# A change to a kernel

A Trainium2 kernel in Tile. Each change is traced through the code before it is run; then its result is given, and at the end why.

## The inputs

The reference program's inputs, by name, type and shape:

~~~text
L0_attn_x: float32 [1, 2048, 512]
L0_attn_Wx: float32 [512, 512]
L0_attn_Ww: float32 [512, 512]
L0_attn_bw: float32 [512]
L0_attn_Wk: float32 [512, 512]
L0_attn_Wv: float32 [512, 512]
L0_attn_Wr: float32 [512, 512]
L0_attn_Wo: float32 [512, 512]
L0_attn_gamma: float32 [512]
L0_attn_beta: float32 [512]
L0_ffn_gate_w: float32 [12, 512]
L0_ffn_w1: float32 [12, 320, 512]
L0_ffn_w2: float32 [12, 512, 320]
L0_ffn_w3: float32 [12, 320, 512]
~~~

## The kernel

This version passes the check below. Parts that the changes do not touch are left out, as marked.

~~~python
from contextlib import ExitStack, nullcontext
import concourse.bass as bass
import concourse.tile as tile
from concourse import mybir
from concourse.masks import make_identity
from concourse._compat import with_exitstack
FP = mybir.dt.float32
I32 = mybir.dt.int32
AF = mybir.ActivationFunctionType
ALU = mybir.AluOpType
AX = mybir.AxisListType
PSUM = bass.MemoryType.PSUM
PE = mybir.EngineType.PE
COMPUTE = {PE, mybir.EngineType.DVE, mybir.EngineType.Activation}
P = 128
C = 512
KT = C // P
HS = 64
L = 64
T_ALL = 2048
TB = 256
NE = 12
FF = 320
BLK = 4
SOON = 2
EARLY = 2
FIXED = 448
SORTED = [448, 384, 384, 384, 384, 384, 320, 320, 320, 256]
NS = len(SORTED)
LATE = 3
OVB = 36
MAXB = T_ALL // P
NCOL = NE * MAXB + 1
WROW = 4 * 2 * FF + 3 * C
EPS = 1e-5
BLOCKS = [1, 2, 4, 8, 16, 32]
NL = 1 + len(BLOCKS)
PAIRS = L + len(BLOCKS) * L // 2
CST, NCST = [], 0
# ... lines 40 to 43 left out
def tile_kernel(ctx: ExitStack, tc: tile.TileContext, x, WxT, Ww, bw, Wk, Wv, Wr, Wo, gamma, beta, gate_wT, wall, same, masks, rev, cst, empty, ids, out):
    nc = tc.nc
    T = x.shape[0]
    NT = T // P
    NB = T // TB
    NCK = TB // L
    NTB = TB // P
    const = ctx.enter_context(tc.tile_pool(name="const", bufs=1))
    resid = ctx.enter_context(tc.tile_pool(name="resid", bufs=1))
    dr = ctx.enter_context(tc.tile_pool(name="dr", bufs=1, space=bass.MemoryType.DRAM))
    xs = resid.tile([P, NT, C], FP, tag="xs", name="xs")
    def load_x(i0, n):
        nc.sync.dma_start(xs[:, i0 : i0 + n, :], x[i0 * P : (i0 + n) * P, :].rearrange("(n p) d -> p n d", p=P))
    ident = const.tile([P, P], FP, tag="ident", name="ident")
    make_identity(nc, ident)
    gam = const.tile([P, KT], FP, tag="gam", name="gam")
    bet = const.tile([P, KT], FP, tag="bet", name="bet")
    nbw = const.tile([P, KT], FP, tag="nbw", name="nbw")
    msk = const.tile([P, NL - 1, L // 2], I32, tag="msk", name="msk")
    eye = const.tile([P, L], FP, tag="eye", name="eye")
    gwT = const.tile([P, KT, NE], FP, tag="gwT", name="gwT")
    revs = const.tile([P, NE], FP, tag="revs", name="revs")
    csts = const.tile([P, NCST], FP, tag="csts", name="csts")
    cc = {n: csts[:, lo : lo + w] for n, lo, w in CST}
    pay = const.tile([P, NT, 2, 2], I32, tag="pay", name="pay")
    sums = const.tile([P, NT + 1, NE], FP, tag="sums", name="sums")
    xd = dr.tile([T, C], FP, tag="xd", name="xd")
    acc = dr.tile([T + BLK * P, C], FP, tag="acc", name="acc")
    places = dr.tile([P * NCOL, 2], I32, tag="places", name="places")
    stash = dr.tile([sum(SORTED[-LATE:-1]), C], FP, tag="stash", name="stash")
# ... lines 74 to 85 left out
    mv = const.tile([P, NT, 2], FP, tag="mv", name="mv")
    rstd = const.tile([P, NT], FP, tag="rstd", name="rstd")
    stat = ctx.enter_context(tc.tile_pool(name="stat", bufs=4))
    def stats(i):
        st = stat.tile([P, 6], FP, tag="st", name="st")
        nc.vector.bn_stats(st, xs[:, i, :])
        nc.vector.bn_aggr(mv[:, i, :], st)
    def root(r, var, n):
        v = stat.tile([P, NT], FP, tag="ve", name="ve")[:, :n]
        t = stat.tile([P, NT], FP, tag="sq", name="sq")[:, :n]
        nc.vector.tensor_scalar_add(v, var, EPS)
        nc.vector.tensor_scalar(t.bitcast(I32), v.bitcast(I32), 1, None, ALU.logical_shift_right)
        nc.vector.tensor_scalar(r.bitcast(I32), t.bitcast(I32), -1.0, float(0x5F375A86), ALU.mult, ALU.add)
        for _ in range(3):
            nc.vector.scalar_tensor_tensor(t, r, -0.5, r, ALU.mult, ALU.mult)
            nc.vector.tensor_mul(t, t, v)
            nc.vector.scalar_tensor_tensor(r, t, 1.5, r, ALU.add, ALU.mult)
    def inv_std(i0, n):
        root(rstd[:, i0 : i0 + n], mv[:, i0 : i0 + n, 1], n)
    def normed(dst, i):
        nc.vector.tensor_scalar(
            dst, xs[:, i, :], mv[:, i, 0:1], rstd[:, i : i + 1], ALU.subtract, ALU.mult
        )
    def load_expert(e):
        w = ewp.tile([P, WROW], FP, tag="w", name="w")
        nc.sync.dma_start(w, wall[e * P : (e + 1) * P, :])
        return w
    with ExitStack() as att:
        aw = att.enter_context(tc.tile_pool(name="aw", bufs=1))
        p2 = att.enter_context(tc.tile_pool(name="p2", bufs=2))
        ps_p = att.enter_context(tc.tile_pool(name="ps_p", bufs=2, space=PSUM))
        ps_a = att.enter_context(tc.tile_pool(name="ps_a", bufs=2, space=PSUM))
        ps_s = att.enter_context(tc.tile_pool(name="ps_s", bufs=1, space=PSUM))
        proj = ctx.enter_context(ExitStack())
        pw = proj.enter_context(tc.tile_pool(name="pw", bufs=1, side="right"))
        wsb = {n: (aw if n == "Wo" else pw).tile([P, KT, C], FP, tag=n, name=n) for n in ("Wa", "Wk", "Wr", "Wv", "Wo")}
        def load_w(queue, to, w):
            queue.dma_start(to, w.rearrange("(k p) n -> p k n", p=P))
        def prepare(b):
            for n in range(NTB):
                stats(b * NTB + n)
            inv_std(b * NTB, NTB)
        def norm(b):
            prepare(b)
            xn = []
            for n in range(NTB):
                t = p2.tile([P, C], FP, tag="xn", name="xn")
                normed(t, b * NTB + n)
                xn.append(t)
            return xn
        taken = []
        def transposed(xn):
            xnT = p2.tile([P, KT, TB], FP, tag="xnT", name="xnT")
            for half in range(KT // 2):
                pool, tag = (ps_p, "psp") if half else (ps_s, "kp")
                ps = pool.tile([P, 2, TB], FP, tag=tag, name="pst")
# ... lines 142 to 158 left out
        def project(w, rhs, take):
            for half in range(KT // 2):
                ps = ps_p.tile([P, 2, TB], FP, tag="psp", name="psp")
# ... lines 162 to 172 left out
        def decays_and_keys(xnT, between=None):
            kT = p2.tile([P, KT, TB], FP, tag="kT", name="kT")
            rT = p2.tile([P, KT, TB], FP, tag="rT", name="rT")
            aT = p2.tile([P, KT, TB], FP, tag="aT", name="aT")
            def take_a(half, ps):
                for j in range(2):
                    m = 2 * half + j
                    nc.scalar.activation(
                        aT[:, m, :], ps[:, j, :], AF.Sigmoid, bias=nbw[:, m : m + 1], scale=-1.0
                    )
            project("Wa", xnT, take_a)
            W = {1: aT.rearrange("p q t -> p (q t)")}
            for B in BLOCKS:
                W[2 * B] = p2.tile([P, KT * TB // (2 * B)], FP, tag=f"W{2 * B}", name=f"W{2 * B}")
# ... lines 187 to 197 left out
        def values(xnT):
            vS = p2.tile([P, NCK, KT, HS], FP, tag="vS", name="vS")
            for n in range(NTB):
                ps = ps_p.tile([P, KT, 2, HS], FP, tag="psp", name="psp")
# ... lines 202 to 214 left out
        def scaled(n, kT, rT, aT, W):
            ts = slice(n * P, (n + 1) * P)
            def decay(B, side):
                w = W[B].rearrange("p (q n) -> p q n", q=KT)[:, :, n * P // B : (n + 1) * P // B]
                w = w.rearrange("p q (i two) -> p q i two", two=2)[:, :, :, side : side + 1]
                return w.to_broadcast([P, KT, P // (2 * B), B])
            qs, ks = {0: rT[:, :, ts]}, {0: kT[:, :, ts], 1: kT[:, :, ts]}
            qs[1] = lvl.tile([P, KT, P], FP, tag="q1", name="q1")
            nc.vector.tensor_mul(qs[1], rT[:, :, ts], aT[:, :, ts])
            for B in BLOCKS:
                q = lvl.tile([P, KT, P], FP, tag=f"q{2 * B}", name=f"q{2 * B}", bufs=3 if 2 * B == L else None)
                k = lvl.tile([P, KT, P], FP, tag=f"k{2 * B}", name=f"k{2 * B}")
# ... lines 227 to 236 left out
        def blocks(ap, B):
            return ap.rearrange("p q (i two b) -> p q i two b", two=2, b=B)
        def levels(n, S, qs, ks, vS, W):
            kp = ps_s.tile([P, 2, KT, HS], FP, tag="kp", name="kp")
# ... lines 241 to 247 left out
            kS = lvl.tile([P, 2, KT, HS], FP, tag="kS", name="kS")
            nc.scalar.copy(kS, kp)
            A = []
            for c in range(2):
                cs = slice(c * L, (c + 1) * L)
                pa = ps_a.tile([P, KT, PAIRS], FP, tag="pa", name="pa")
                for p in range(KT):
                    for l in range(NL):
                        B = BLOCKS[l - 1] if l else 0
# ... lines 257 to 264 left out
                a = lvl.tile([P, KT, L], FP, tag="A", name="A", bufs=4)
# ... lines 266 to 274 left out
            sp = ps_s.tile([P, 2, KT, HS], FP, tag="kp", name="sp")
# ... lines 276 to 283 left out
            for c in range(2):
                new = p2.tile([P, KT, HS], FP, tag="state", name="state", bufs=6)
# ... lines 286 to 290 left out
        def mixed(n, A, states, q, vS):
            yp = ps_s.tile([P, KT, P], FP, tag="yp", name="yp")
            for c in range(2):
                cs = slice(c * L, (c + 1) * L)
                for p in range(KT):
                    for h in range(2):
                        hp = slice(h * HS, (h + 1) * HS)
                        nc.tensor.matmul(yp[hp, p, cs], states[c][hp, p, :], q[hp, p, cs], start=True, stop=False)
                        nc.tensor.matmul(yp[hp, p, cs], vS[hp, 2 * n + c, p, :], A[c][hp, p, :], start=False, stop=True)
            yT = p2.tile([P, KT, P], FP, tag="yT", name="yT")
            nc.scalar.copy(yT, yp)
            return yT
        def residual(i, yT, raw=False):
            ps = ps_p.tile([P, C], FP, tag="psp", name="psp")
            for k in range(KT):
                nc.tensor.matmul(ps, yT[:, k, :], wsb["Wo"][:, k, :], start=(k == 0), stop=(k == KT - 1))
            nc.vector.tensor_add(xs[:, i, :], xs[:, i, :], ps)
            if not raw:
                stats(i)
        laid = []
        class Sorted:
            def __init__(self, i0, n, raw=False):
                self.i0, self.n, self.raw = i0, n, raw
                self.tiles = range(i0, i0 + n)
                if raw:
                    self.transpose()
                    stats(i0)
                inv_std(i0, n)
                for i in self.tiles:
                    normed(xs[:, i, :], i)
                    rows = slice(i * P, (i + 1) * P)
                    nc.sync.dma_start(xd[rows, :], xs[:, i, :])
                    nc.sync.dma_start(acc[rows, :], xs[:, i, :])
            def transpose(self):
                self.xT = []
                for j, i in enumerate(self.tiles):
                    pool, tag = (ps_p, "psp") if j else (ps_s, "kp")
                    ps = pool.tile([P, KT, P], FP, tag=tag, name="pst")
                    for k in range(KT):
                        nc.tensor.transpose(ps[:, k, :], xs[:, i, k * P : (k + 1) * P], ident)
                    xT = rt.tile([P, KT, P], FP, tag="xT", name="xT")
                    nc.scalar.copy(xT, ps)
                    self.xT.append(xT)
            def small(self, tag, *dims):
                return rt.tile([P, *dims], FP, tag=f"{tag}{self.n}", name=tag)
            def score(self):
                n = self.n
                plg = ps_p.tile([P, n, NE], FP, tag="psp", name="lg")
# ... lines 339 to 355 left out
                def wide(ap):
                    return ap.unsqueeze(2).to_broadcast([P, n, NE])
# ... lines 358 to 377 left out
            def place(self):
                n, i0 = self.n, self.i0
                pr = ps_p.tile([P, n, NE], FP, tag="psp", name="pr")
# ... lines 381 to 392 left out
                at = rt.tile([P, 3, 2 * n], I32, tag=f"at{n}", name="at")
# ... lines 394 to 410 left out
        class Soon:
            def __init__(self, i0):
                self.done = ctx.enter_context(ExitStack())
                pool = self.done.enter_context(tc.tile_pool(name="soon", bufs=1, side="right"))
                self.xgT = pool.tile([P, KT, SOON * P], FP, tag="soon_xgT", name="soon_xgT")
                self.h = pool.tile([P, 3, SOON * P], FP, tag="soon_h", name="soon_h")
                self.sg = pool.tile([P, SOON * P], FP, tag="soon_sg", name="soon_sg")
                self.y = pool.tile([P, SOON, C], FP, tag="soon_y", name="soon_y")
                self.pool, self.rows = pool, xd[0 : i0 * P, :]
                self.tab = pool.tile([P, EARLY, SOON, 2], I32, tag="soon_tab", name="soon_tab")
                self.src = pool.tile([P, EARLY, SOON], I32, tag="soon_src", name="soon_src")
                lack = stat.tile([P, NT], FP, tag="ve", name="lack")[:, 0:EARLY]
                self.w = pool.tile([P, WROW], FP, tag="soon_w", name="soon_w")
                nc.sync.dma_start(self.w, wall[0:P, :])
                ps = ps_p.tile([P, NE], FP, tag="psp", name="psl")
# ... lines 426 to 433 left out
            def gather(self, e):
                self.xg = self.pool.tile([P, SOON, C], FP, tag="soon_xg", name="soon_xg")
                for j in range(SOON):
                    nc.gpsimd.indirect_dma_start(
                        self.xg[:, j, :], None, self.rows, bass.IndirectOffsetOnAxis(ap=self.src[:, e, j : j + 1], axis=0)
                    )
            def transpose(self):
                ps = ps_a.tile([P, KT, PAIRS], FP, tag="pa", name="psx")
                for k in range(KT):
                    for j in range(SOON):
                        nc.tensor.transpose(ps[:, k, j * P : (j + 1) * P], self.xg[:, j, k * P : (k + 1) * P], ident)
                half = slice(0, KT // 2), slice(KT // 2, KT)
                nc.scalar.copy(self.xgT[:, half[0], :], ps[:, half[0], :])
                nc.vector.tensor_copy(self.xgT[:, half[1], :], ps[:, half[1], :])
                self.gather(1)
            def product(self, n):
                f, u = n // 2, n % 2
                if not u:
                    self.ps = ps_a.tile([P, KT, PAIRS], FP, tag="pa", name="psg")
# ... lines 453 to 458 left out
                R = FF - 2 * P
# ... lines 460 to 468 left out
            def outputs(self):
                w2 = self.w[:, KT * 2 * FF : WROW].rearrange("p (f d) -> p f d", f=3)
                self.adds = []
                for j in range(SOON):
                    ps = ps_p.tile([P, C], FP, tag="psp", name="pso")
# ... lines 474 to 489 left out
        with ExitStack() as once:
            two = once.enter_context(tc.tile_pool(name="two", bufs=1))
            wxT = two.tile([P, KT, C], FP, tag="wxT", name="wxT")
            ww = two.tile([P, KT, C], FP, tag="ww", name="ww")
# ... lines 494 to 506 left out
            with tc.manual_schedule(engines={PE}):
                ps = [ps_a.tile([P, 2, C], FP, tag="pa", name="psm") for _ in range(KT // 2)]
                ps = [ps[i // 2][:, i % 2, :] for i in range(KT)]
                for k in range(KT):
# ... lines 511 to 514 left out
                    if k == 1:
                        whole = const.tile([P, NE + NS], I32, tag="whole", name="whole")
                        key, whole = whole[:, NE:].bitcast(FP), whole[:, 0:NE]
                        lesser = const.tile([P, NE], FP, tag="lesser", name="lesser")
                        psl = ps_p.tile([P, NE], FP, tag="psp", name="psl")
# ... lines 520 to 526 left out
        lvl = att.enter_context(tc.tile_pool(name="lvl", bufs=2))
        rt = att.enter_context(tc.tile_pool(name="rt", bufs=2))
        state = p2.tile([P, KT, HS], FP, tag="state", name="state", bufs=6)
        nc.vector.memset(state, 0.0)
        with tc.manual_schedule(engines={PE}):
# ... lines 532 to 600 left out
            total = ps_s.tile([P, NE], FP, tag="kp", name="total")
            nc.tensor.matmul(total, cc["ones"], sums[:, NT, :], start=True, stop=True)
            with tc.issue_after(last.placed):
                nc.vector.scalar_tensor_tensor(key, total[:, EARLY:NE], 16.0, revs[:, EARLY:NE], ALU.mult, ALU.add)
                nc.vector.tensor_scalar_add(whole, total, float(P - 1))
            soon.product(4)
            soon.outputs()
    ewp = ctx.enter_context(tc.tile_pool(name="ew", bufs=3))
    tabp = ctx.enter_context(tc.tile_pool(name="tab", bufs=1))
    def small(tag, *dims, dt=FP):
        return tabp.tile([P, *dims], dt, tag=tag, name=tag)
    tab = small("tab", NCOL, 2, dt=I32)
    src = small("src", EARLY * MAXB, dt=I32)
    loaded = nc.sync.dma_start(tab.rearrange("p c w -> p (c w)"), places.rearrange("(p c) w -> p (c w)", p=P))
    which = small("which", NS, NS)
    wix = small("wix", NS, dt=I32)
    with tc.issue_after(last.placed):
        above = small("above", NS, NS)
        order = small("order", NS)
        def over_places(ap):
            return ap.unsqueeze(1).to_broadcast([P, NS, NS])
        def over_experts(ap):
            return ap.unsqueeze(2).to_broadcast([P, NS, NS])
        nc.vector.tensor_tensor(above, over_places(key), over_experts(key), ALU.is_gt)
        nc.vector.tensor_reduce(order, above, AX.X, ALU.add)
        nc.vector.tensor_tensor(which, over_places(order), over_experts(cc["block"][:, 0:NS]), ALU.is_equal)
        nc.vector.tensor_mul(above, which, over_places(cc["first"][:, EARLY:NE]))
        nc.vector.tensor_reduce(order, above, AX.X, ALU.add)
        nc.vector.tensor_scalar(wix, order, 1.0 / MAXB, cc["row"], ALU.mult, ALU.add)
    ids, to, come, share = small("ids", NS, BLK), small("to", NS, BLK, dt=I32), small("come", NS, BLK, dt=I32), small("share", NS, BLK)
    picked, token = small("picked", NS, BLK, NS), small("token", NS, BLK)
    def entries():
        cols = tab[:, EARLY * MAXB : NE * MAXB, :].rearrange("p (e m) w -> p e m w", m=MAXB)[:, :, 0:BLK, :]
        nc.vector.tensor_copy(token, cols[:, :, :, 0])
        for result, part in ((ids, token), (share, cols[:, :, :, 1].bitcast(FP))):
            nc.vector.tensor_mul(
                picked,
                which.unsqueeze(2).to_broadcast([P, NS, BLK, NS]),
                part.rearrange("p e j -> p j e").unsqueeze(1).to_broadcast([P, NS, BLK, NS]),
            )
            nc.vector.tensor_reduce(result, picked, AX.X, ALU.add)
            if result is ids:
                nc.vector.tensor_scalar_min(come, ids, float(T - 1))
                nc.vector.tensor_copy(to, ids)
    def beyond():
        cap, nb, ov, end, step = (small(t, NE) for t in ("cap", "nb", "ov", "end", "step"))
        first, blocks = small("first", NE), small("blocks", NE, dt=I32)
        nc.vector.memset(cap[:, 0:EARLY], float(FIXED))
        nc.vector.tensor_mul(above, which.rearrange("p r e -> p e r"), over_places(cc["caps"]))
        nc.vector.tensor_reduce(cap[:, EARLY:NE], above, AX.X, ALU.add)
        nc.vector.tensor_copy(ov, whole)
        nc.vector.tensor_sub(ov, ov, cap)
        nc.vector.tensor_scalar(ov, ov, float(P - 1), None, ALU.is_gt)
        nc.vector.tensor_scalar(blocks, whole, 7, None, ALU.logical_shift_right)
        nc.vector.tensor_copy(nb, blocks)
        nc.vector.tensor_copy(blocks, cap)
        nc.vector.tensor_scalar(blocks, blocks, 7, None, ALU.logical_shift_right)
        nc.vector.tensor_copy(first, blocks)
        nc.vector.tensor_sub(nb, nb, first)
        nc.vector.tensor_mul(ov, ov, nb)
        nc.vector.tensor_copy(end[:, 0:1], ov[:, 0:1])
        for e in range(1, NE):
            nc.vector.tensor_add(end[:, e : e + 1], end[:, e - 1 : e], ov[:, e : e + 1])
        more = small("more", 2, dt=I32)
        nc.vector.tensor_copy(more[:, 0:1], end[:, NE - 1 : NE])
        nc.vector.tensor_scalar(more[:, 1:2], end[:, NE - 1 : NE], 1.0, None, ALU.min)
        past = small("past", OVB, NE)
        own, beg, at, room, half = (small(t, OVB) for t in ("own", "beg", "at", "room", "half"))
        full, keep = small("full", OVB, dt=I32), small("keep", OVB)
        wrow, prow = small("wrow", OVB, dt=I32), small("prow", OVB, dt=I32)
        ends = end.unsqueeze(1).to_broadcast([P, OVB, NE])
        nc.vector.memset(step, 0.0)
        nc.vector.tensor_sub(step[:, 0 : NE - 1], cap[:, 1:NE], cap[:, 0 : NE - 1])
        nc.vector.tensor_tensor(past, cc["block"].unsqueeze(2).to_broadcast([P, OVB, NE]), ends, ALU.is_ge)
        nc.vector.tensor_reduce(own, past, AX.X, ALU.add)
        weighted = small("weighted", OVB, NE)
        nc.vector.tensor_mul(weighted, past, step.unsqueeze(1).to_broadcast([P, OVB, NE]))
        nc.vector.tensor_reduce(room, weighted, AX.X, ALU.add)
# ... lines 679 to 682 left out
        nc.vector.tensor_scalar(full, full, 7, None, ALU.logical_shift_right)
        nc.vector.tensor_copy(at, full)
        nc.vector.scalar_tensor_tensor(half, at, float(-P), room, ALU.mult, ALU.add)
        nc.vector.tensor_sub(beg, cc["block"], beg)
        nc.vector.tensor_add(at, at, beg)
        nc.vector.scalar_tensor_tensor(at, own, float(MAXB), at, ALU.mult, ALU.add)
        nc.vector.tensor_scalar(at, at, float(NCOL - 1), None, ALU.min)
        nc.vector.tensor_scalar(prow, at, cc["lane"], None, ALU.add)
        nc.vector.tensor_scalar(own, own, float(NE - 1), float(P), ALU.min, ALU.mult)
        nc.vector.tensor_scalar(wrow, own, cc["row"], None, ALU.add)
        nc.vector.tensor_scalar(beg, beg, 0.0, None, ALU.is_equal)
        nc.vector.tensor_scalar(half, half, 1.0, None, ALU.min)
        nc.vector.tensor_mul(half, half, beg)
        nc.vector.tensor_scalar(keep, half, cc["low"], 1.0, ALU.mult, ALU.add)
        return more, wrow, prow, keep
    with ExitStack() as moe:
        xg_ = moe.enter_context(tc.tile_pool(name="xg", bufs=2))
        hp_ = moe.enter_context(tc.tile_pool(name="h", bufs=2))
        sg_ = moe.enter_context(tc.tile_pool(name="sg", bufs=3))
        yp_ = moe.enter_context(tc.tile_pool(name="y", bufs=5))
        ps_o = moe.enter_context(tc.tile_pool(name="ps_o", bufs=2, space=PSUM))
        ps_g = moe.enter_context(tc.tile_pool(name="ps_g", bufs=4, space=PSUM))
        ps_x = moe.enter_context(tc.tile_pool(name="ps_x", bufs=2, space=PSUM))
        R = FF - 2 * P
        queue, done = [], []
        def rows(ap, i, n):
            return ap[i * P : (i + n) * P, :].rearrange("(n p) d -> p n d", p=P)
        def gather(cols):
            xg = xg_.tile([P, BLK, C], FP, tag="xg", name="xg")
            for j, (col, n) in enumerate(cols):
                ins = nc.gpsimd.indirect_dma_start(
                    xg[:n, j, :], None, xd[:, :], bass.IndirectOffsetOnAxis(ap=col[:n], axis=0)
                )
                queue[:] = [ins.ins]
            return xg
        def columns(xg, sizes, xgT, ks):
            N = sum(sizes)
            for k in ks:
                ps = ps_x.tile([P, BLK * P], FP, tag="psx", name="psx")
                for j, n in enumerate(sizes):
                    nc.tensor.transpose(
                        ps[:, j * P : j * P + n], xg[:n, j, k * P : (k + 1) * P], ident[:n, :n]
                    )
                copy = nc.vector.tensor_copy if k % 2 else nc.scalar.copy
                copied = copy(xgT[:, k, 0:N], ps[:, 0:N]).ins
                if k % 2:
                    done[:] = [copied]
        def turned():
            return xg_.tile([P, KT, BLK * P], FP, tag="xgT", name="xgT")
        def gathered(xg, sizes):
            xgT = turned()
            columns(xg, sizes, xgT, range(KT))
            return xgT
        def hidden(w, xgT, N, between=None):
            w13 = w[:, 0 : KT * 2 * FF].rearrange("p (k f) -> p k f", k=KT)
            h = hp_.tile([P, 3, BLK * P], FP, tag="h", name="h")
            def product(c0):
                ps = ps_g.tile([P, BLK * P], FP, tag="psg", name="psg")
                for k in range(KT):
                    nc.tensor.matmul(
                        ps[:, 0:N], w13[:, k, c0 : c0 + P], xgT[:, k, 0:N], start=(k == 0), stop=(k == KT - 1)
                    )
                return ps
            for f in range(3):
                if f < 2:
                    g, u, n = product(2 * f * P)[:, 0:N], product((2 * f + 1) * P)[:, 0:N], P
                else:
                    ps = product(4 * P)
                    g, u, n = ps[0:R, 0:N], ps[R : 2 * R, 0:N], R
                sg = sg_.tile([P, BLK * P], FP, tag="sg", name="sg")
                nc.scalar.activation(sg[:n, 0:N], g, AF.Sigmoid)
                with tc.issue_after(begun[0]) if begun else nullcontext():
                    nc.vector.tensor_mul(sg[:n, 0:N], sg[:n, 0:N], g)
                    done[:] = [nc.vector.tensor_mul(h[:n, f, 0:N], sg[:n, 0:N], u).ins]
                if between is not None:
                    between(f)
            return h
        SYNC = mybir.DependencyInfo(mybir.DependencyClass.Sync, mybir.DependencyReason.DATA)
        earlier = list(soon.adds)
        def products(w, h, cols, together=False):
            w2 = w[:, KT * 2 * FF : WROW].rearrange("p (f d) -> p f d", f=3)
            for j0 in range(0, len(cols), 2 if together else 1):
                some = list(enumerate(cols))[j0 : j0 + (2 if together else 1)]
                ps = [ps_o.tile([P, C], FP, tag="pso", name="pso") for _ in some]
                for f in range(3):
                    n = P if f < 2 else R
                    for (j, (_, _, m)), p in zip(some, ps):
                        nc.tensor.matmul(
                            p[:m], h[:n, f, j * P : j * P + m], w2[:n, f, :], start=(f == 0), stop=(f == 2)
                        )
                for (j, (wg, to, m)), p in zip(some, ps):
                    yield j, p[:m], wg[:m], to[:m]
        def weighted(ps, wg):
            m = ps.shape[0]
            y = yp_.tile([P, C], FP, tag="y", name="y")
            nc.scalar.activation(y[:m], ps, AF.Copy, scale=wg)
            return y[:m]
        def at(ap):
            return bass.IndirectOffsetOnAxis(ap=ap, axis=0)
        def apart(ins, before):
            for n, i in enumerate(ins):
                for other in ins[:n]:
                    tc.declare_no_dep(i, other, reason="rows of different tokens")
                for other in before:
                    tc.add_manual_dep(i, other.name, SYNC, reason="rows of the same tokens")
            before[:] = ins
        def outputs(w, h, cols):
            apart(
                [
                    nc.gpsimd.indirect_dma_start(
                        acc[:, :], at(to), weighted(ps, wg), None, compute_op=ALU.add
                    ).ins
                    for _, ps, wg, to in products(w, h, cols)
                ],
                earlier,
            )
        ORDER = mybir.DependencyInfo(mybir.DependencyClass.NoSync, mybir.DependencyReason.DATA)
        mz, rz, less = small("mz", 8, 2), small("rz", 2, 8), small("less", NT)
        nc.vector.memset(mz, 1.0)
        line = []
        def behind(*ins):
            for i in ins:
                for other in line:
                    tc.add_manual_dep(i, other.name, ORDER, reason="issue order")
                line[:] = [i]
        def rows_of(group):
            rows = []
            for ix, m in group.source:
                t = late_.tile([P, C], FP, tag="ga", name="ga", bufs=8)
                ins = nc.gpsimd.indirect_dma_start(t[:m], None, acc[0:T, :], at(ix[:m])).ins
                for other in earlier:
                    tc.add_manual_dep(ins, other.name, SYNC, reason="rows of the same tokens")
                behind(ins)
                rows.append(t)
            return rows
        def stashed(group, y, j):
            row = stash_row(group, j)
            nc.sync.dma_start(stash[row : row + y.shape[0], :], y)
        def fetched(group, j, z):
            n = groups.index(group) - len(groups) + LATE - 1
            m = z.shape[0]
            behind(
                nc.gpsimd.indirect_dma_start(
                    z, None, stash[0 : first_column[n + 1], :], at(near[:m, n, j : j + 1]),
                    bounds_check=first_column[n + 1] - 1, oob_is_err=False, compute_op=ALU.add,
                ).ins
            )
        def joined(z, ps, wg):
            nc.vector.scalar_tensor_tensor(z, ps, wg, z, ALU.mult, ALU.add)
        def late_stats(zs, n0):
            for n, z in enumerate(zs, n0):
                m = z.shape[0]
                st = stat.tile([P, 6], FP, tag="st", name="st")
                nc.vector.bn_stats(st[:m], z)
                nc.vector.bn_aggr(mz[:m, n, :], st[:m])
        def late_roots(n0, n):
            to = slice(n0, n0 + n)
            root(rz[:, 0, to], mz[:, to, 1], n)
            nc.vector.scalar_tensor_tensor(rz[:, 1, to], mz[:, to, 0], -1.0, rz[:, 0, to], ALU.mult, ALU.mult)
        def layernorm(zs, n0, split=False):
            done = []
            for n, z in enumerate(zs, n0):
                m = z.shape[0]
                o = late_.tile([P, C], FP, tag="o", name="o", bufs=6)[:m]
                if split and n % 2:
                    nc.vector.tensor_scalar(o, z, mz[:m, n, 0:1], rz[:m, 0, n : n + 1], ALU.subtract, ALU.mult)
                else:
                    nc.scalar.activation(o, z, AF.Identity, bias=rz[:m, 1, n : n + 1], scale=rz[:m, 0, n : n + 1])
                done.append(o)
            return done
        put = []
        def placed(done, cols):
            for o, to in zip(done, cols):
                ins = nc.gpsimd.indirect_dma_start(
                    out[:, :], at(to[: o.shape[0]]), o, None, bounds_check=T - 1, oob_is_err=False
                ).ins
                for other in put:
                    tc.declare_no_dep(ins, other, reason="rows of different tokens")
                put.append(ins)
                behind(ins)
        def blocks(n):
            return [(j, min(P, n - j * P)) for j in range((n + P - 1) // P)]
        class Group:
            def __init__(self, cols, expert=None, nth=None):
                self.expert, self.nth = expert, nth
                self.sizes = [n for _, n in cols]
                self.N = sum(self.sizes)
                self.source, self.place = [], []
                for j, n in cols:
                    if nth is not None:
                        what = come[:, nth, j : j + 1], share[:, nth, j : j + 1], to[:, nth, j : j + 1]
                    elif j < SOON:
                        entry = soon.tab[:, expert, j, :]
                        what = soon.src[:, expert, j : j + 1], entry[:, 1:2].bitcast(FP), entry[:, 0:1]
                    else:
                        entry, col = tab[:, expert * MAXB + j, :], expert * MAXB + j
                        what = src[:, col : col + 1], entry[:, 1:2].bitcast(FP), entry[:, 0:1]
                    self.source.append((what[0], n))
                    self.place.append((what[1], what[2], n))
        def load_row(ix):
            w = ewp.tile([P, WROW], FP, tag="w", name="w")
            nc.gpsimd.indirect_dma_start(w, None, wall[:, :], bass.IndirectOffsetOnAxis(ap=ix, axis=0))
            return w
        groups = [Group(blocks(FIXED)[:SOON], expert=1), Group(blocks(FIXED)[SOON:], expert=1)]
        groups.append(Group(blocks(FIXED)[SOON:], expert=0))
        groups += [Group(blocks(n), nth=r) for r, n in enumerate(SORTED)]
        weights = {(0, None): soon.w, (1, None): load_expert(1)}
        def load_sorted(r, after=(), kind=SYNC):
            if r < NS:
                weights[None, r] = w = ewp.tile([P, WROW], FP, tag="w", name="w")
                row = nc.values_load(
                    wix[0:1, r : r + 1], engines=(mybir.EngineType.SP,), min_val=0, max_val=(NE - 1) * P
                )
                ins = nc.sync.dma_start(w, wall[bass.ds(row, P), :]).ins
                for other in after:
                    tc.add_manual_dep(ins, other.name, kind, reason="rows that are needed first")
        final = small("final", LATE, BLK, dt=I32)
        near = small("near", LATE - 1, BLK, dt=I32)
        first_column = [sum(g.N for g in groups[len(groups) - LATE : len(groups) - LATE + n]) for n in range(LATE + 1)]
        def stash_row(group, j):
            return first_column[groups.index(group) - len(groups) + LATE] + j * P
        def owners():
            wide = first_column[LATE]
            seen, row, same = small("seen", wide), small("numb", wide), small("same", wide)
            flag, found, none = small("flag", 1), small("found", 1), small("none", 1)
            line_ = small("line", P)
            ps = ps_x.tile([P, BLK * P], FP, tag="psx", name="psi")
            diag = tabp.tile([P, P], FP, tag="diag", name="diag", bufs=2)
            nc.vector.tensor_scalar(diag, ident, cc["row"], None, ALU.mult)
            nc.tensor.matmul(ps[:, 0:P], cc["ones"], diag, start=True, stop=True)
            nc.scalar.copy(line_, ps[:, 0:P])
            for n in range(LATE):
                group, nth = groups[n - LATE], NS - LATE + n
                ps = ps_x.tile([P, BLK * P], FP, tag="psx", name="psi")
                for j, m in enumerate(group.sizes):
                    diag = tabp.tile([P, P], FP, tag="diag", name="diag", bufs=2)
                    nc.vector.tensor_scalar(diag, ident, ids[:, nth, j : j + 1], None, ALU.mult)
                    nc.tensor.matmul(ps[:, j * P : j * P + m], cc["ones"], diag[:, 0:m], start=True, stop=True)
                    c = first_column[n] + j * P
                    nc.vector.tensor_scalar_add(row[:, c : c + m], line_[:, 0:m], float(stash_row(group, j) + 1))
                nc.scalar.copy(seen[:, first_column[n] : first_column[n + 1]], ps[:, 0 : group.N])
            for n in range(LATE):
                lo, hi = first_column[n], first_column[n + 1]
                for j in range(len(groups[n - LATE].sizes)):
                    mine = ids[:, NS - LATE + n, j : j + 1]
                    if n < LATE - 1:
                        nc.vector.tensor_scalar(same[:, hi:wide], seen[:, hi:wide], mine, None, ALU.is_equal)
                        nc.vector.tensor_reduce(flag, same[:, hi:wide], AX.X, ALU.max)
                        nc.vector.scalar_tensor_tensor(
                            final[:, n, j : j + 1], flag, float(2 * T), mine, ALU.mult, ALU.add
                        )
                    else:
                        nc.vector.tensor_copy(final[:, n, j : j + 1], mine)
                    if n:
                        nc.vector.scalar_tensor_tensor(
                            same[:, 0:lo], seen[:, 0:lo], mine, row[:, 0:lo], ALU.is_equal, ALU.mult
                        )
                        nc.vector.tensor_reduce(found, same[:, 0:lo], AX.X, ALU.max)
                        nc.vector.tensor_scalar(none, found, 0.0, float(2 * T), ALU.is_equal, ALU.mult)
                        nc.vector.scalar_tensor_tensor(
                            near[:, n - 1, j : j + 1], found, -1.0, none, ALU.add, ALU.add
                        )
        xgT = gathered(soon.xg, groups[0].sizes)
        with tc.issue_after(done[0]):
            begun = [nc.vector.tensor_scalar_min(src, tab[:, 0 : EARLY * MAXB, 0], float(T - 1)).ins]
        pending = None
        for g, group in enumerate(groups[:-LATE]):
            nxt = gather(groups[g + 1].source)
            if g == 1:
                with tc.issue_after(loaded.ins):
                    load_sorted(0, queue)
                    load_sorted(1, queue)
            w = weights[group.expert, group.nth]
            h = hidden(w, xgT, group.N)
            if g == 0:
                with tc.issue_after(done[0]):
                    entries()
            if g == 2:
                with tc.issue_after(done[0]):
                    more, wrow, prow, keep = beyond()
            if g == 3:
                owners()
            xgT = gathered(nxt, groups[g + 1].sizes)
            if pending is not None:
                outputs(*pending)
            pending = (w, h, group.place)
            if g >= 3:
                load_sorted(g - 1)
        soon.done.close()
        late_ = moe.enter_context(tc.tile_pool(name="late", bufs=1, side="right"))
        a, b, c = groups[-LATE:]
        w_a = weights[None, a.nth]
        def hidden_and_turned(w, xgT, group, xg, ahead):
            to = turned()
            def between(f):
                if f == 1:
                    columns(xg, ahead.sizes, to, range(KT // 2))
            h = hidden(w, xgT, group.N, between)
            columns(xg, ahead.sizes, to, range(KT // 2, KT))
            return h, to
        with tc.manual_schedule(engines=COMPUTE):
# ... lines 984 to 987 left out
            nxt = gather(c.source)
            z_a, z_b, z_c = ([t[:m] for t, m in zip(rows_of(g), g.sizes)] for g in (a, b, c))
            for i in range(0, NT, 2):
                ins = nc.sync.dma_start(xs[:, i : i + 2, :], rows(acc, i, 2)).ins
            load_sorted(NS - 1, [ins], ORDER)
            w_b = weights[None, b.nth]
            h_b, xgT = hidden_and_turned(w_b, xgT, b, nxt, c)
            done_stats = 0
            def tokens(n):
                nonlocal done_stats
                for i in range(done_stats, min(done_stats + n, NT)):
                    stats(i)
                done_stats += n
            tokens(4)
            for j, ps, wg, _ in products(w_a, h_a, a.place):
                y = weighted(ps, wg)
                stashed(a, y, j)
                behind(nc.gpsimd.tensor_add(z_a[j], y, z_a[j]).ins)
            tokens(8)
            late_stats(z_a[:2], 0)
            tokens(2)
            for j, ps, wg, _ in products(w_b, h_b, b.place):
                stashed(b, weighted(ps, wg), j)
                if j == 1:
                    late_stats(z_a[2:], 2)
                    tokens(2)
                if j == 2:
                    inv_std(0, NT)
                    nc.vector.scalar_tensor_tensor(less, mv[:, :, 0], -1.0, rstd, ALU.mult, ALU.mult)
                joined(z_b[j], ps, wg)
                fetched(b, j, z_b[j])
            for j, z in enumerate(z_c):
                fetched(c, j, z)
            def last_norm(i):
                if i % 3 == 2:
                    normed(xs[:, i, :], i)
                else:
                    nc.scalar.activation(
                        xs[:, i, :], xs[:, i, :], AF.Identity, bias=less[:, i : i + 1], scale=rstd[:, i : i + 1]
                    )
                if i % 2:
                    nc.sync.dma_start(rows(out, i - 1, 2), xs[:, i - 1 : i + 1, :])
            def between(f):
                for i in range(6 * f, min(6 * f + 6, NT)):
                    last_norm(i)
            w_c = weights[None, c.nth]
            h_c = hidden(w_c, xgT, c.N, between)
            late_roots(0, len(z_a))
            o = layernorm(z_a, 0)
            n = len(o)
            late_stats(z_b, n)
            late_roots(n, len(z_b))
            for j, ps, wg, _ in products(w_c, h_c, c.place, together=True):
                joined(z_c[j], ps, wg)
                late_stats(z_c[j : j + 1], n + len(z_b) + j)
            o += layernorm(z_b, n)
            n = len(o)
            late_roots(n, len(z_c))
            o += layernorm(z_c, n, split=True)
            late = list(zip(z_a + z_b + z_c, [final[:, g, j : j + 1] for g in range(LATE) for j in range(len(groups[g - LATE].sizes))]))
            placed(o, [col for _, col in late])
        begun.clear()
        n_more = nc.values_load(more[0:1, 0:1], min_val=0, max_val=OVB)
        n_some = nc.values_load(more[0:1, 1:2], min_val=0, max_val=1)
        with tc.For_i(0, n_some, 1):
            for z, col in late:
                nc.gpsimd.indirect_dma_start(
                    acc[:, :], at(col[: z.shape[0]]), z, None, bounds_check=T - 1, oob_is_err=False
                )
        with tc.For_i(0, n_more, 1) as o:
            ix = xg_.tile([P, 3], I32, tag="ix", name="ix")
            entry = xg_.tile([P, 2], I32, tag="entry", name="entry")
            kept = xg_.tile([P, 2], FP, tag="kept", name="kept")
            nc.vector.tensor_copy(ix[:, 0:1], wrow[:, bass.ds(o, 1)])
            nc.vector.tensor_copy(ix[:, 1:2], prow[:, bass.ds(o, 1)])
            nc.vector.tensor_copy(kept[:, 0:1], keep[:, bass.ds(o, 1)])
            nc.gpsimd.indirect_dma_start(entry, None, places[:, :], bass.IndirectOffsetOnAxis(ap=ix[:, 1:2], axis=0))
            nc.vector.tensor_scalar_min(ix[:, 2:3], entry[:, 0:1], float(T - 1))
            nc.vector.tensor_mul(kept[:, 1:2], kept[:, 0:1], entry[:, 1:2].bitcast(FP))
            w = load_row(ix[:, 0:1])
            xgT = gathered(gather([(ix[:, 2:3], P)]), [P])
            for known in (earlier, line, put):
                known.clear()
            block = Group([], expert=1)
            block.source = [(ix[:, 2:3], P)]
            zs = rows_of(block)
            for _, ps, wg, to_ in products(w, hidden(w, xgT, P), [(kept[:, 1:2], entry[:, 0:1], P)]):
                joined(zs[0], ps, wg)
                nc.gpsimd.indirect_dma_start(acc[:, :], at(to_), zs[0], None)
            late_stats(zs, 0)
            late_roots(0, 1)
            placed(layernorm(zs, 0), [entry[:, 0:1]])
def kernel(**inputs):
    import numpy as np
    import concourse.bacc as bacc
    from concourse.bass_utils import run_bass_kernel_spmd
    a = {k: np.asarray(v) for k, v in inputs.items()}
    B, T, D = a["L0_attn_x"].shape
    def columns(v):
        return v.reshape(KT, P).T
    s, t = np.arange(L)[:, None], np.arange(L)[None, :]
    same = np.tile((s == t).astype(np.float32), (2, 1))
    which = [((t // n == s // n + 1) & (s // n % 2 == 0))[:, np.arange(L) // n % 2 == 1] for n in BLOCKS]
    mask = np.tile(np.stack(which, 1).astype(np.int32), (2, 1, 1))
# ... lines 1092 to 1102 left out
    cst = {
        "upper": p < n,
        "ones": np.ones((P, P)),
        "first": np.tile(P * MAXB * np.arange(NE), (P, 1)),
        "block": np.tile(np.arange(OVB), (P, 1)),
# ... lines 1108 to 1111 left out
        "caps": np.tile(SORTED, (P, 1)),
    }
    cst = np.concatenate([cst[c].astype(np.float32) for c, _, _ in CST], axis=1)
    empty = np.zeros((P, NCOL, 2), np.int32)
    empty[:, :, 0] = B * T + p + P * (np.arange(NCOL)[None, :] % MAXB % BLK)
    ids = np.zeros((P, T // P, 2, 2), np.int32)
    ids[:, :, :, 0] = (p + P * np.arange(T // P)[None, :])[:, :, None]
    given = {
        "x": a["L0_attn_x"].reshape(B * T, D),
# ... lines 1121 to 1130 left out
        "rev": np.tile(np.arange(NE, 0, -1, dtype=np.float32), (P, 1)),
        "cst": cst,
        "empty": empty.reshape(P, -1),
        "ids": ids.reshape(P, -1),
    }
    nc = bacc.Bacc("TRN2", target_bir_lowering=False, num_devices=1)
    arrays, args = {}, []
    for n, v in given.items():
        v = np.ascontiguousarray(v)
        arrays[f"in_{n}"] = v
        args.append(nc.dram_tensor(f"in_{n}", v.shape, mybir.dt.from_np(v.dtype), kind="ExternalInput").ap())
    args.append(nc.dram_tensor("out", (B * T, D), FP, kind="ExternalOutput").ap())
    with tile.TileContext(nc) as tc:
        tile_kernel(tc, *args)
    r = run_bass_kernel_spmd(nc, [arrays], core_ids=[0])
    return r.results[0]["out"].reshape(B, T, D)
~~~

## The check

Each version is built for the chip and then run in the instruction-level simulator with its race detector on. The run must end, and the outputs must be finite and agree with the reference within bounds. A version can fail by a data race, a semaphore race, a deadlock, NaN or inf, wrong values, a read of memory that it has not written, or a refusal by the build. The simulator fills memory that was never written with NaN and refuses most reads of bytes that still belong to an earlier tile. Tile gives a tile its slot at its first write; tiles of one tag take their slots in the order in which the code first writes them, while other ready work may be reordered; a deadlock over slots is found when the kernel is built.

## Change 1, to the kernel above

~~~diff
--- before.py
+++ after.py
@@ -661,9 +661,8 @@
         nc.vector.tensor_copy(end[:, 0:1], ov[:, 0:1])
         for e in range(1, NE):
             nc.vector.tensor_add(end[:, e : e + 1], end[:, e - 1 : e], ov[:, e : e + 1])
-        more = small("more", 2, dt=I32)
-        nc.vector.tensor_copy(more[:, 0:1], end[:, NE - 1 : NE])
-        nc.vector.tensor_scalar(more[:, 1:2], end[:, NE - 1 : NE], 1.0, None, ALU.min)
+        more = small("more", 1, dt=I32)
+        nc.vector.tensor_copy(more, end[:, NE - 1 : NE])
         past = small("past", OVB, NE)
         own, beg, at, room, half = (small(t, OVB) for t in ("own", "beg", "at", "room", "half"))
         full, keep = small("full", OVB, dt=I32), small("keep", OVB)
@@ -1044,20 +1043,14 @@
             n = len(o)
             late_roots(n, len(z_c))
             o += layernorm(z_c, n, split=True)
-            late = list(zip(z_a + z_b + z_c, [final[:, g, j : j + 1] for g in range(LATE) for j in range(len(groups[g - LATE].sizes))]))
-            placed(o, [col for _, col in late])
+            placed(o, [final[:, g, j : j + 1] for g in range(LATE) for j in range(len(groups[g - LATE].sizes))])
         begun.clear()
         n_more = nc.values_load(more[0:1, 0:1], min_val=0, max_val=OVB)
-        n_some = nc.values_load(more[0:1, 1:2], min_val=0, max_val=1)
-        with tc.For_i(0, n_some, 1):
-            for z, col in late:
-                nc.gpsimd.indirect_dma_start(
-                    acc[:, :], at(col[: z.shape[0]]), z, None, bounds_check=T - 1, oob_is_err=False
-                )
         with tc.For_i(0, n_more, 1) as o:
             ix = xg_.tile([P, 3], I32, tag="ix", name="ix")
             entry = xg_.tile([P, 2], I32, tag="entry", name="entry")
-            kept = xg_.tile([P, 2], FP, tag="kept", name="kept")
+            kept = xg_.tile([P, 3], FP, tag="kept", name="kept")
+            ids_ = xg_.tile([P, LATE, BLK], I32, tag="ids_", name="ids_")
             nc.vector.tensor_copy(ix[:, 0:1], wrow[:, bass.ds(o, 1)])
             nc.vector.tensor_copy(ix[:, 1:2], prow[:, bass.ds(o, 1)])
             nc.vector.tensor_copy(kept[:, 0:1], keep[:, bass.ds(o, 1)])
@@ -1070,6 +1063,14 @@
                 known.clear()
             block = Group([], expert=1)
             block.source = [(ix[:, 2:3], P)]
+            nc.vector.tensor_copy(kept[:, 2:3], cc["block"][:, bass.ds(o, 1)])
+            nc.vector.tensor_scalar(kept[:, 2:3], kept[:, 2:3], float(2 * T), None, ALU.mult)
+            nc.vector.tensor_scalar(ids_, final, kept[:, 2:3], None, ALU.add)
+            for g, zs in enumerate((z_a, z_b, z_c)):
+                for j, z in enumerate(zs):
+                    nc.gpsimd.indirect_dma_start(
+                        acc[:, :], at(ids_[: z.shape[0], g, j : j + 1]), z, None, bounds_check=T - 1, oob_is_err=False
+                    )
             zs = rows_of(block)
             for _, ps, wg, to_ in products(w, hidden(w, xgT, P), [(kept[:, 1:2], entry[:, 0:1], P)]):
                 joined(zs[0], ps, wg)
~~~

### Trace

1. The diff, hunk by hunk.
 - `beyond`: `more` shrinks from two int32 columns to one and the `min` with 1 goes.
 - After `layernorm`: the list `late` goes, and `placed` receives the same `final` columns directly.
 - After `begun.clear()`: register `n_some` and its `For_i` go, with eight scatters of z tiles into `acc`.
 - Loop head: `kept` grows to three columns, and a tile `ids_` [P, 3, 4] int32 joins `xg_` (bufs=2).
 - Loop body: three VectorE instructions build `kept[:, 2:3]` and `ids_`, and eight scatters of `z_a`, `z_b`, `z_c` into `acc` now stand before `rows_of(block)`, whose result takes tag `ga` in `late_`.

2. `more`. The remaining copy writes all of `more` from `end[:, NE - 1 : NE]`, an fp32 to int32 conversion into SBUF as before. `values_load(more[0:1, 0:1])` reads that column. `more[0:1, 1:2]` has no reader left. `return more, wrow, prow, keep` is unchanged, so nothing is missing under that name.

3. `placed(o, ...)`. `z_a` has sizes 128, 128, 64; `z_b` the same; `z_c` 128, 128. The comprehension over `LATE` groups yields 3 + 3 + 2 = 8 columns, and `o` holds eight tiles. The pairing equals the old one.

4. Does the index trick write exactly once? `cc["block"]` is `arange(OVB)`, 36 columns, and the loop trip is at most 36. Trip 0 gives shift 0, so `ids_` equals `final`. Trip 1 gives 4096, above `T - 1` = 2047, so every row is skipped by the bounds check. Trip 35 gives 143360, exact in fp32. Rows marked as duplicates carry `2 * T` plus the id and are skipped in trip 0. Padding ids start at `B * T` by `empty`, so with T = 2048 they are skipped as well. The arithmetic closes. The per-partition scalar `kept[:, 2:3]` is fp32 in SBUF, a legal operand.

5. Order in DRAM. Trip 0 must scatter the late rows before the block's rows are gathered from `acc[0:T, :]`. The scatters name `acc[:, :]`, and the gather reads an overlapping range, so a tracked read-after-write exists. The Trainium skill states that a DMA reading what another wrote needs that one's completion semaphore, not queue order; the tracked dependency supplies such a wait. `known.clear()` clears only the manual lists. No `declare_no_dep` covers the new scatters. With zero trips neither the scatter nor its reader runs, and `out` was already written by `placed`; no rows are lost.

6. Is every byte that `ids_` reads written? The new instruction reads all twelve columns of `final`. `owners` writes `final[:, n, j : j + 1]` only for `j` in the group sizes: (0, 0..2), (1, 0..2), (2, 0..1). Columns (0, 3), (1, 3), (2, 2), (2, 3) get no printed write, and `final` has no memset. So four columns per partition are read unwritten. Their values go only to unused `ids_` columns, but the read itself takes place whenever the loop body runs. `tabp` also opens after the attention pools close, so those bytes may still belong to an earlier tile. This is a real fault of class G, conditional on at least one overflow trip. The printed lines do not give the routing data, so the trip count is not known.

7. Slots of `ga`. `rows_of` allocates `late_.tile([P, C], ..., tag="ga", bufs=8)`. Groups a, b, c take 3 + 3 + 2 = 8 slots, all of them. The loop body asks for a ninth tile, which needs the slot of one of these eight, such as `z_a[0]`. Before the change, the last readers of `z_a[0]` stood in the separate `n_some` loop, finished before the overflow loop began, so the slot was free there. Now `z_a[0]`, like the other seven, is read by a scatter inside the overflow loop, and the ninth tile is first written later in that same body.

8. Can that slot be released between the two? In trip 0, the scatter of `z_a[0]` could complete, then the gather fills the slot. In trip 1 the same traced scatter reads `z_a[0]` again, although the slot now holds the block's rows. The rows are out of bounds then, but the builder sees an ordinary read and knows nothing of the index values. A release that is valid for every trip must come after the loop, since `z_a[0]` is written outside it and read in its body. The gather inside the loop then waits for a release that only follows the loop's end: a cycle over slots, found at build regardless of the data. If the release is instead placed inside the body, trip 1 would read bytes of another tile, a G fault that depends on the trip count if the build lets it through. Which placement is used does not follow from a printed line.

9. Remaining places. `ids_` adds 48 bytes and `kept` 4 bytes per slot, two slots each; growth is small. Both are allocated and written inside the body. Loop variable `zs` is rebound by `rows_of(block)` before `joined` uses it. The name `o` is the loop register inside `For_i`, as `bass.ds(o, 1)` needs. GpSimd touches no PSUM in the new lines. These close.

10. Weighing. The shifted indices and the `acc` ordering hold. Two faults stand: the unwritten columns of `final`, met only if an overflow trip runs, and the ninth `ga` tile while all eight outer tiles remain live across the loop. The second would be met first, at build, and would not depend on the input. A pass remains possible if the release lands in the body and the data cause no overflow trip. The forecast is a deadlock over the `ga` slots, with the unwritten read as the runner-up.

Verdict before the run: it deadlocks (chance of passing: 27 in 100).

### Result

The version deadlocked.

~~~text
DeadlockException: Deadlock detected!
Tile ga_8101 (needed by I-8104, InstDMACopy from kernel.py::811) is waiting for a slot of tag 'ga' (without tag= or offset=, a tile's tag is its name) of pool 'late' (bufs=8); all of that tag's slots are held by ga_7600, ga_7604, ga_7608, ga_7612, ga_7616, ga_7620, ga_7624, ga_7628.
If the tiles on a line above must be live at the same time, raise bufs= for their tag or give some of them another tag.
  line 1144, in kernel: with tile.TileContext(nc) as tc:
~~~

## Trying a fix

Steps 7 and 8 found it: ga_8101, needed by I-8104, is the loop's ninth tile, and ga_7600 to ga_7628 are the eight z tiles holding the bufs=8 slots of pool 'late'. A ninth slot is required. Step 6's unwritten columns of `final` are mended too.

~~~diff
--- before.py
+++ after.py
@@ -808,5 +808,5 @@
             rows = []
             for ix, m in group.source:
-                t = late_.tile([P, C], FP, tag="ga", name="ga", bufs=8)
+                t = late_.tile([P, C], FP, tag="ga", name="ga", bufs=9)
                 ins = nc.gpsimd.indirect_dma_start(t[:m], None, acc[0:T, :], at(ix[:m])).ins
                 for other in earlier:
@@ -1066,6 +1066,7 @@
             nc.vector.tensor_copy(kept[:, 2:3], cc["block"][:, bass.ds(o, 1)])
             nc.vector.tensor_scalar(kept[:, 2:3], kept[:, 2:3], float(2 * T), None, ALU.mult)
-            nc.vector.tensor_scalar(ids_, final, kept[:, 2:3], None, ALU.add)
             for g, zs in enumerate((z_a, z_b, z_c)):
+                cols = slice(0, len(zs))
+                nc.vector.tensor_scalar(ids_[:, g, cols], final[:, g, cols], kept[:, 2:3], None, ALU.add)
                 for j, z in enumerate(zs):
                     nc.gpsimd.indirect_dma_start(
~~~

Eight z tiles can stay live across the loop while the block's rows use the ninth slot. `late` grows by 2 KiB to 30 KiB of printed tiles, below the 32 KiB of the closed `soon` pool on that side. Each shifted index comes from a column that `owners` wrote. The remaining risk is a further fault that the deadlock hid, such as a dependency inside the loop; a pass is likely. Chance of passing: 85 in 100.

The patched version passed the check.

The run confirms that nine `ga` slots let the build finish and that the outputs pass; the patched version was not run on a chip. `ga_8101` is the ninth tile of its tag that needs a slot; the loop itself makes only that one. Slot hunk: a cure, since the eight outer tiles keep their slots on every trip. It gives up 2 KiB per partition and no part of the change. The `ids_` hunk closes step 6's read by construction, but no run tested it alone, and the trip count is not shown.

## Why change 1 failed

The rule comes from the message: tiles that are live together need that many slots, or another tag. A tile written before a `For_i` and read in its body is read again on every trip, so its slot cannot pass to a tile of the body; that the release falls after the loop is likely, as no printed line shows it. Before the change, the `n_some` loop held the last reads and closed before the overflow loop opened.

On a chip. The build stops while the instructions are being ordered, so no program exists and nothing reaches a chip.

The trace in hindsight. Step 8 decided it, on the count of step 7. Step 8 left open where the release falls, which no printed line gives; the message settles that the build found no free slot, so its alternative of trip 1 reading another tile's bytes did not arise.

Step 6's four unwritten columns of `final`, (0, 3), (1, 3), (2, 2) and (2, 3), are correctly counted. The patched version does not read them: `cols = slice(0, len(zs))` takes three, three and two columns. Whether the check would have reported the read was not run.

To carry over. When reads of tiles written outside a `For_i` move into its body, count those tiles as holding their slots for the whole loop, and check that any tile of the same tag made in the body still finds a slot that they do not hold.
